# A change to a kernel

A Trainium2 kernel in raw Bass. Each change is traced through the code before it is run; then its result is given, and at the end why.

## The inputs

From the reference program:

~~~python
kernel_name = 'mk_conv_preact_d4_conv_nchw16_02b452'
~~~

The reference program's inputs, by name, type and shape:

~~~text
x: float32 [4, 16, 512, 512]
L0_conv_blk1_w1: float32 [1, 3, 5, 5]
L0_conv_blk1_b1: float32 [1]
L0_conv_blk1_w2: float32 [1, 3, 5, 5]
L0_conv_blk1_b2: float32 [1]
L0_conv_blk1_w3: float32 [1, 3, 5, 5]
L0_conv_blk1_b3: float32 [1]
L0_conv_blk1_a: float32 []
L0_conv_blk1_b: float32 []
L0_conv_blk1_c: float32 []
L0_conv_blk2_w1: float32 [1, 3, 5, 5]
L0_conv_blk2_b1: float32 [1]
L0_conv_blk2_w2: float32 [1, 3, 5, 5]
L0_conv_blk2_b2: float32 [1]
L0_conv_blk2_w3: float32 [1, 3, 5, 5]
L0_conv_blk2_b3: float32 [1]
L0_conv_blk2_a: float32 []
L0_conv_blk2_b: float32 []
L0_conv_blk2_c: float32 []
L1_conv_weight_int8: float32 [16, 16, 3, 3]
L1_conv_scale_weight: float32 [16]
L1_conv_bias: float32 [16]
L3_conv_w_real: float32 [16, 16, 3, 3]
L3_conv_w_imag: float32 [16, 16, 3, 3]
L3_conv_b_real: float32 [16]
L3_conv_b_imag: float32 [16]
~~~

## The kernel

This version passes the check below. Parts that the changes do not touch are left out, as marked.

~~~python
from contextlib import ExitStack
from dataclasses import dataclass
import numpy as np
import concourse.bass as bass
from concourse import mybir
F32 = mybir.dt.float32
F16 = mybir.dt.float16
ALU = mybir.AluOpType
ACT = mybir.ActivationFunctionType
AX = mybir.AxisListType
NB, NC, NH, NW = 4, 16, 512, 512
PAD = 8
# ... lines 13 to 25 left out
def constants():
# ... lines 27 to 57 left out
        r, ch = p // 16, p % 16
# ... lines 59 to 105 left out
    hcs = np.zeros((128, 4, 32), np.float32)
    hcs[:, :, 0:3] = np.stack([np.ones((128, 4)), np.cos(th * h), np.sin(th * h)], 2)
    c["hcs"] = hcs
    sn = np.zeros(NW)
# ... lines 110 to 117 left out
        self.sem, self.n = sem, 0
# ... lines 119 to 122 left out
def dram(t, off, ap):
    return bass.AP(tensor=t.tensor, offset=t.offset + off, ap=ap)
def over(t, dims):
    return bass.AP(tensor=t.tensor, offset=t.offset, ap=[list(t.ap[0])] + dims)
# ... lines 127 to 129 left out
class Kernel:
    def __init__(self, nc, top, a, k, out):
        self.nc, self.top, self.a, self.k, self.out = nc, top, a, k, out
# ... lines 133 to 136 left out
        self.x2 = nc.dram_tensor("x2", (NB, 128, NC, 4, NW), F32).ap()
        self.x3 = nc.dram_tensor("x3", (NB, 128, NC, 4, NW), F32).ap()
        self.wtab = nc.dram_tensor("wtab", (64, 128, 1792), F16).ap()
        self.mom = nc.dram_tensor("mom", (NB, 4, 3, NC, NW), F32).ap()
        sb = self.sb
        self.ones = sb(top, "ones", [128, 128], F32)
# ... lines 143 to 145 left out
        self.wq = sb(top, "wq", [128, 2, 3, 128], F16)
        self.whq = sb(top, "whq", [128, 2, 2, 128], F16)
        self.swq = sb(top, "swq", [128, 2], F32)
        self.bf = sb(top, "bf", [128, NC], F32)
        self.gm = sb(top, "gm", [128, 6, 96], F32)
        self.vm = sb(top, "vm", [48, 2, 6, 48], F16)
        self.sv = sb(top, "sv", [128, 2], F32)
        self.blhs = sb(top, "blhs", [2, 128], F32)
# ... lines 154 to 161 stand in the diff
    def ps(self, ctx, name, shape, dt=F32):
        return ctx.enter_context(self.nc.psum_tensor(name, shape, dt))
    def sem(self, name):
        return self.top.enter_context(self.nc.semaphore(name))
# ... lines 166 to 168 left out
        self.sem = sem
# ... lines 170 to 172 left out
    def step(self, v, ins):
        self.tick(ins)
        v.wait_ge(self.sem, self.tick.n)
        return self.tick.n
# ... lines 177 to 205 left out
def spread_p(p, ch_sem, marks, K, mv, psum, n, s_pe):
    p.wait_ge(ch_sem, marks[0])
    p.matmul(psum[:, 0:n], K.ones[:, :], mv[:, :, 0], start=True, stop=True).then_inc(s_pe, 1)
    p.wait_ge(ch_sem, marks[1])
    p.matmul(psum[:, 0:n], K.ones[:, :], K.f_t[0][:, 0:n], start=True, stop=True).then_inc(s_pe, 1)
def own(v, ch, K, dst, tab, tmp):
    mine = K.pt[:, 8:16]
    each = bass.AP(tensor=mine.tensor, offset=mine.offset, ap=[list(mine.ap[0]), [0, NB], [1, 8]])
    tv = tmp[:, 0:32].rearrange("p (b g) -> p b g", g=8)
    ch.step(v, v.tensor_tensor(tv, tab[:, 0:32].rearrange("p (b g) -> p b g", g=8), each, ALU.mult))
    ch.step(v, v.tensor_reduce(dst, tv, AX.X, ALU.add))
def layer0(K):
    nc, a, k, top = K.nc, K.a, K.k, K.top
    sb, ps, sem = K.sb, K.ps, K.sem
    xs, ys, x, x1 = K.xs, K.ys, K.x, K.x1
    f_t, rstd, ones, pt = K.f_t, K.rstd, K.ones, K.pt
    cscale, cbias, wq, swq, gm, vm, sv, blhs = K.cscale, K.cbias, K.wq, K.swq, K.gm, K.vm, K.sv, K.blhs
    NU = NB * 16
    NG = 8 * NB
    with ExitStack() as ctx:
        xin = [sb(ctx, f"a_x{i}", [128, 2, 2048], F32) for i in range(2)]
# ... lines 227 to 247 left out
        st = sb(ctx, "c_st", [128, 8, 6], F32)
        win = [sb(ctx, "c_w0", [128, 16, RW], F16)]
        with ExitStack() as inner:
# ... lines 251 to 261 left out
            p1 = ps(inner, "p1", [128, 512])
            p3 = ps(inner, "p3", [128, 3, 2, 512])
        win.append(sb(ctx, "c_w1", [128, 16, RW], F16))
        pp = ps(ctx, "c_p", [128, 4, 512])
# ... lines 266 to 274 left out
        c_pe, c_act, c_hi, c_lo, c_pad, c_bn, c_mm, c_ag = (sem("c_" + n) for n in ("pe", "act", "hi", "lo", "pad", "bn", "mm", "ag"))
        w_c, w_f, w_t, w_sel, w_hi = (sem("w_" + n) for n in ("c", "f", "t", "sel", "hi"))
        w_td = [sem(f"w_td{i}") for i in range(2)]
        ch = Chain(a_v)
        mark = {}
        def place(u):
            blk, r = divmod(u, NU)
# ... lines 282 to 286 left out
        def rows(t, u, m, row, chan):
            blk, b, p, half = place(u)
# ... lines 289 to 299 left out
        def xwin(u):
            return xin[u % 2][:, 0, :].rearrange("p (g w) -> p g w", w=NW)
# ... lines 302 to 315 left out
        with nc.Block() as block:
            @block.vector
            def _(v):
# ... lines 319 to 348 left out
                def square():
                    v.wait_ge(w_p, 1)
                    ch.step(v, v.tensor_copy(cc[:, :, :].rearrange("p b d -> p (b d)"), p1[0:96, 0:18]))
                    sq_ = c2[0:27, 8:26].rearrange("p (b d) -> p b d", b=2)
# ... lines 353 to 454 left out
                def table(ht, z):
# ... lines 456 to 467 left out
                    v.tensor_tensor(mwh[z][:, 1], mw[z][:, 1], mwh[z][:, 0], ALU.subtract).then_inc(w_f, 1)
                def halves(u, g):
# ... lines 470 to 479 left out
                    v.scalar_tensor_tensor(lo, tl[:, :], YS, hi, ALU.mult, ALU.subtract).then_inc(c_lo, 1)
                def total(u, g):
                    blk, b, p, half = place(u)
                    n, xw, tl = 4 * u + g, xwin(u), tt_[(4 * u + g) % 3]
                    v.wait_ge(c_act, n + 1)
                    if g == 0:
                        v.wait_ge(c_xd[u % 2], 32 * ((u - NU) // 2 + 1))
                    v.tensor_tensor(xw[:, g, :], tl[:, :], xw[:, g, :], ALU.add).then_inc(c_lo, 1)
                    v.wait_ge(c_lo, n + 1)
# ... lines 489 to 500 stand in the diff
                ch.step(v, v.memset(ones[:, :], 1.0))
                ch.step(v, v.memset(we[:, :, :, :], 0.0))
# ... lines 503 to 513 left out
                for u in range(2 * NU):
                    blk, b, p, half = place(u)
                    for g in range(4):
# ... lines 517 to 523 left out
                        if (u, g) in ((2, 2), (3, 1)):
                            mark["v", u] = ch.n
# ... lines 526 to 533 stand in the diff
                    p.wait_ge(a_v, mark["m", i])
                    p.matmul(ap[:, 0:1], ones[:, :], am[:, :, 0], start=True, stop=True).then_inc(a_p, 1)
                def p1_(i):
                    p.wait_ge(a_v, mark["d", i])
                    p.matmul(ap[:, 1:2], ones[:, :], d0, start=True, stop=True).then_inc(a_p, 1)
                def products(u, g):
                    blk, b, pr, half = place(u)
# ... lines 541 to 598 left out
            def _(s):
# ... lines 600 to 606 left out
                def evict(u, g):
                    blk, b, _, half = place(u)
# ... lines 609 to 612 left out
                    s.activation(tt_[n % 3][:, :], pp[:, n % 4, :], ACT.Tanh,
                                 bias=cbias[:, blk:blk + 1], scale=cscale[:, blk:blk + 1]).then_inc(c_act, 1)
# ... lines 615 to 681 left out
            def _(e):
# ... lines 683 to 695 left out
                def load(u):
                    blk, b, p, half = place(u)
                    src = ys if blk else xs
                    if u >= 2:
                        e.wait_ge(c_pe, 4 * (u - 1))
                    elif u == 1:
                        e.wait_ge(a_v, mark["wc"])
                    if blk:
                        r = 16 * b + 2 * min(7, p + 1) + 2
                        e.wait_ge(c_yd[0], n_ys(r))
                        e.wait_ge(c_yd[1], n_ys(r + 1))
                    else:
                        e.wait_ge(a_sd, n_xs(8 * b + min(7, p + 1) + 1))
                    if u == 0:
                        for g, gp, h8 in ((g, gp, h8) for g in range(4) for gp in range(2) for h8 in range(2)):
                            e.dma_start(win[0][gp + 2 * h8:128:4, 4 * g:4 * g + 4].rearrange("p k w -> p (k w)"),
                                        dram(xs, pair(0, gp, 0, 4 * g) + h8 * (8 * VP - RW), [[CP, 16], [RW, 2], [1, 4 * RW]])).then_inc(c_l0[g // 2], 16)
                        return
                    for gp in (0, 1) if p == 0 else (p + 1,):
                        for h8 in range(2):
                            e.dma_start(win[half][gp % 2 + 2 * h8:128:4].rearrange("p k w -> p (k w)"),
                                        dram(src, pair(b, gp, 0, 16 * half) + h8 * (8 * VP - RW), [[CP, 16], [RW, 2], [1, 16 * RW]])).then_inc(c_ld[half], 16)
# ... lines 718 to 724 stand in the diff
                    for m in range(2):
                        e.dma_start(xwin(u)[m::2], rows(x, u, m, NW, NH * NW)).then_inc(c_xd[u % 2], 16)
                def store_y(u):
                    blk, b, p, half = place(u)
                    e.wait_ge(c_pad, 2 * (u + 1))
                    for j in (0, 2, 1, 3):
                        y = yt[u % 2][32 * j:32 * j + 32].rearrange("p r l w -> p r (l w)")
                        for m, gp, slot in [(0, p, 1), (1, p + 1, 0)] + [(1, 0, 0)] * (p == 0) + [(0, 8, 1)] * (p == 7):
                            e.dma_start(dram(ys, pair(b, gp, slot, 16 * half + j), [[VP, 16], [4 * RW, 4], [1, RW]]), y[m::2]).then_inc(c_yd[u % 2], 16)
                def store_x1(u):
                    e.wait_ge(c_lo, 4 * u + 4)
                    blk, b, p, half = place(u)
                    for m, z in ((m, z) for m in range(2) for z in range(2)):
                        e.dma_start(dram(x1[b], (2 * p + m) * 4 * NW + (2 * half + z) * NW, [[4 * NC * NW, 64], [64 * 4 * NC * NW, 2], [1, NW]]),
                                    xwin(u)[m::2, 2 * z:2 * z + 2]).then_inc(c_1d[u % 2], 16)
# ... lines 740 to 762 left out
                for u in range(2 * NU):
                    blk, b, p, half = place(u)
# ... lines 765 to 783 left out
                for q in range(2):
                    e.wait_ge(c_1d[q], 64 * (NU // 2))
                    e.wait_ge(w_td[q], 16 * 32)
def layer1(K, F):
# ... lines 788 to 795 stand in the diff
        id32 = sb(ctx, "d_id", [128, 128], F32)
        mx = sb(ctx, "d_mx", [128, 2, 32], F32)
        mxt = sb(ctx, "d_mxt", [64, 1], F32)
        mxd = sb(ctx, "d_mxd", [64, 64], F32)
        sm = sb(ctx, "d_sm", [128, 40], F32)
        qm = sb(ctx, "d_qm", [128, 4], F32)
        qr = sb(ctx, "d_qr", [128, 4], F32)
        qb = sb(ctx, "d_qb", [128, 4], F32)
# ... lines 804 to 811 stand in the diff
        sx = sb(ctx, "d_sx", [128, 4, NW], F32)
        sq_ = sb(ctx, "d_sq", [128, 4, NW + 2], F16)
        qs = sb(ctx, "d_qs", [128, 2, 4], F32)
# ... lines 815 to 823 stand in the diff
        mark = {}
        with nc.Block() as block:
            @block.vector
            def _(v):
# ... lines 828 to 834 stand in the diff
                    v.wait_ge(d_c, i + 1)
                    v.tensor_scalar(q, q, 127.0, -127.0, ALU.min, ALU.max).then_inc(d_q, 1)
                def measure(n):
                    i, j = divmod(n, 4)
                    b, g = divmod(i, 16)
                    s = st[b % 2]
                    v.wait_ge(d_x, n + 1)
                    if (g, j) == (0, 0) and b >= 2:
                        v.wait_ge(d_ag, b - 1)
                    v.bn_stats(s[:, 4 * g + j, :], xin[i % NXD][:, j, :]).then_inc(d_bn, 1)
# ... lines 845 to 865 stand in the diff
                ch.step(v, v.tensor_scalar(sm[:, 1:2], sm[:, 0:1], 1.0 / 128, None, ALU.mult))
                ch.step(v, v.reciprocal(sm[:, 2:3], sm[:, 1:2]))
                ch.step(v, v.tensor_scalar(rstd[:, 0:32], rstd[:, 0:32], sm[:, 2:3], None, ALU.mult))
                ch.step(v, v.tensor_tensor(sm[:, 3:4], swq[:, 0:1], sm[:, 1:2], ALU.mult))
                own(v, ch, K, qm[:, :], mean, tmp)
                own(v, ch, K, qr[:, :], rstd, tmp)
                ch.step(v, v.scalar_tensor_tensor(qb[:, :], qm[:, :], -1.0, qr[:, :], ALU.mult, ALU.mult))
                mark["ready"] = ch.n
# ... lines 874 to 886 stand in the diff
                    for n in range(4 * i, 4 * i + 4):
# ... lines 888 to 890 left out
                measure(NT - 1)
# ... lines 892 to 908 stand in the diff
            @block.tensor
            def _(p):
                def halo(i):
                    h = hq[i % 3]
                    p.wait_ge(d_hd[i % 3], 128 * (i // 3 + 1))
                    if i >= 2:
                        p.wait_ge(d_x, 4 * (i - 1))
                    for jj in range(2):
                        for dx in range(2):
                            for wl in range(2):
# ... lines 919 to 925 stand in the diff
                    for j in range(4):
# ... lines 927 to 942 stand in the diff
                    p.wait_ge(d_v, mark[m])
# ... lines 944 to 957 stand in the diff
                    if i >= NR:
                        s.wait_ge(d_c, i - NR + 1)
                    s.activation(tq[i % NR][:, :, :], xin[i % NXD][:, :, :], ACT.Identity, bias=qb[:, b:b + 1], scale=qr[:, b:b + 1]).then_inc(d_n, 1)
                def whole(i):
                    t = tq[i % NR][:, :, :]
                    s.wait_ge(d_n, i + 1)
                    s.activation(t, t, ACT.Identity, bias=up[:, 0:1]).then_inc(d_r, 1)
                def small(i):
                    s.wait_ge(d_r, i + 1)
                    if i >= NQ:
                        s.wait_ge(d_pe, 4 * (i - NQ + 1))
                        s.wait_ge(d_h, i - NQ + 2)
                    s.activation(qt[i % NQ][:, :, 1:NW + 1], tq[i % NR][:, :, :], ACT.Identity, bias=down[:, 0:1]).then_inc(d_c, 1)
# ... lines 971 to 977 stand in the diff
                    if 0 <= i + 1 < NI:
# ... lines 979 to 986 stand in the diff
                q.memset(sx[:, :, :], 0.0).then_inc(d_z, 1)
                q.memset(up[:, :], MAGIC).then_inc(d_z, 1)
                q.memset(down[:, :], -MAGIC).then_inc(d_z, 1)
# ... lines 990 to 995 stand in the diff
            def _(e):
                def item(t, i):
                    b, g = divmod(i, 16)
                    return dram(t[b], g * 512 * NW, [[4 * NW, 128], [1, 4 * NW]])
                def load(i):
                    if i >= NXD:
# ... lines 1002 to 1007 stand in the diff
                def load_seams():
                    e.wait_ge(d_z, 1)
                    for b in range(NB):
                        for s_, row, j in ((0, 127, 1), (1, 0, 0)):
                            e.dma_start(sx[32 * b + 16 * s_:32 * b + 16 * s_ + 16, j:j + 3, :].rearrange("p a w -> p (a w)"),
                                        dram(K.x1[b], (row * NC * 4 + s_) * NW, [[4 * NW, 16], [1, 3 * NW]])).then_inc(d_sl, 16)
                def halo(i):
                    b, g = divmod(i, 16)
                    if i >= 3:
                        e.wait_ge(d_h, i - 2)
                    else:
                        e.wait_ge(d_z, 8 + 2 * NQ)
                    if g == 0:
                        e.wait_ge(d_v, mark["seam_q"])
                    if g < 15:
                        e.wait_ge(d_q, i + 2)
                    else:
                        e.wait_ge(d_q, i + 1)
                    above = qt[(i - 1) % NQ][112:128] if g else sq_[32 * b:32 * b + 16]
                    below = qt[(i + 1) % NQ][0:16] if g < 15 else sq_[32 * b + 16:32 * b + 32]
                    for z in range(2):
                        for t in range(2):
                            for s_, src in enumerate((above, below)):
                                p0 = 64 * z + 32 * t + 16 * s_
                                e.dma_start(hq[i % 3][p0:p0 + 16].rearrange("p a w -> p (a w)")[:, 0:2 * (NW + 2) - t],
                                            src[:, 2 * z:2 * z + 2].rearrange("p a w -> p (a w)")[:, t:]).then_inc(d_hd[i % 3], 16)
                e.dma_start(id32[:, :], k["id32"]).then_inc(d_id, 16)
# ... lines 1035 to 1037 left out
                e.dma_start(F.cs[:, :, :, :], dram(k["cs"], 0, [[0, 128], [1, 1024]])).then_inc(F.sem, 16)
                e.dma_start(F.hil[:, :, :, :, :], k["hil"]).then_inc(F.sem, 16)
                e.dma_start(F.phi[:, :, :], k["phi"]).then_inc(F.sem, 16)
                e.dma_start(F.id16[:, :], k["id16"]).then_inc(F.sem, 16)
                e.dma_start(F.bmov[:, :], k["bmov"].rearrange("a b c -> a (b c)")).then_inc(F.sem, 16)
                for i in range(NI + 2):
                    if i < NI:
                        halo(i)
                    if i >= 2:
# ... lines 1047 to 1066 stand in the diff
        vl = [sb(ctx, f"e_vl{i}", [128, 2, 4, NW], F16) for i in range(2)]
        st = [sb(ctx, f"e_st{i}", [128, 4, 6], F32) for i in range(2)]
        mo = [sb(ctx, f"e_mo{i}", [128, NW], F32) for i in range(2)]
        mv3 = sb(ctx, "e_mv", [128, 64, 2], F32)
# ... lines 1071 to 1080 stand in the diff
            return max(0, 128 * j - 8), min(512, 128 * j + 136)
# ... lines 1082 to 1094 stand in the diff
                        v.scalar_tensor_tensor(xi[:, hb, :], po[:, n % 3, :], 1.0 / (17 * GS), xi[:, hb, :], ALU.mult, ALU.add).then_inc(e_x, 1)
                        for h_ in ([hb - 1] if hb else []) + ([3] if hb == 3 else []):
                            v.wait_ge(e_x, 4 * i + h_ + 1)
                            if h_ == 0 and i >= 2:
                                v.wait_ge(e_ag, i - 1)
                            v.bn_stats(s[:, h_, :], xi[:, h_, :]).then_inc(e_bn, 1)
                    v.wait_ge(e_bn, 4 * (i + 1))
                    v.bn_aggr(mv3[:, i, :], s[:, :, :].rearrange("p a b -> p (a b)")).then_inc(e_ag, 1)
                bias = over(K.bf[:, :], [[0, NB], [1, NC]])
                two = over(mean[:, :], [[1, 32], [0, 2]])
                v3, v2 = nb[:, :].rearrange("p (b c) -> p b c", c=NC), nb[:, :].rearrange("p (t c) -> p t c", c=2)
# ... lines 1106 to 1111 stand in the diff
                    if 1 <= z <= NI:
                        second(z - 1)
                v.wait_ge(e_ag, NI)
                m3 = mv3[:, :, 0].rearrange("p (b c) -> p b c", c=NC)
                ch.step(v, v.tensor_tensor(m3, m3, bias, ALU.add))
                mark["sum"] = spread_v(v, ch, K, mv3, pv[:, 0, :], 64, e_p, 0)
                mi, vi = mean[:, :].rearrange("p (g c) -> p g c", c=2), f_t[1][:, :].rearrange("p (g c) -> p g c", c=2)
# ... lines 1119 to 1127 left out
                mark["rt"] = root(v, ch, e_rt, 1, ve, sq, r0, t, f_t[0][:, 0:32], rstd[:, 0:32], EPS5)
                ch.step(v, v.tensor_scalar(rstd[:, 0:32], rstd[:, 0:32], GS, None, ALU.mult))
            @block.tensor
            def _(p):
                def first(i):
                    h = hl[i % 3]
# ... lines 1134 to 1140 stand in the diff
                            p.wait_ge(e_vl, 3 * (i - 1) + wb)
                        for hb in range(4):
                            c0, c1 = cols(hb)
                            for l in range(2):
                                t = p.matmul(pg[:, c0:c1], h[:, l, hb, 128 * wb:128 * wb + 128], band[:, c0 - 128 * hb + 8:c1 - 128 * hb + 8],
                                             start=(hb == 0 and l == 0), stop=(hb == 3 and l == 1), skip_group_check=True)
                        t.then_inc(e_pv, 1)
                def second(i):
# ... lines 1149 to 1151 left out
                    for hb in range(4):
                        n = 4 * i + hb
                        pg = po[:, n % 3, :]
                        if n >= 3:
                            p.wait_ge(e_x, n - 2)
                        for wb in range(4):
                            c0, c1 = cols(wb)
                            for l in range(2):
                                t = p.matmul(pg[:, c0:c1], v[:, l, wb, 128 * hb:128 * hb + 128], band[:, c0 - 128 * wb + 8:c1 - 128 * wb + 8],
                                             start=(wb == 0 and l == 0), stop=(wb == 3 and l == 1), skip_group_check=True)
                        t.then_inc(e_po, 1)
                def third(i):
                    p.wait_ge(e_x, 4 * i + 4)
# ... lines 1165 to 1171 stand in the diff
                    if z < NI:
                        first(z)
# ... lines 1174 to 1179 left out
                spread_p(p, e_v, mark["sum"], K, mv3, pv[:, 0, :], 64, e_p)
            @block.scalar
            def _(s):
# ... lines 1183 to 1197 stand in the diff
                        s.wait_ge(e_pv, n + 1)
                        if wb == 0 and i >= 2:
                            s.wait_ge(e_po, 4 * (i - 1))
                        s.activation(vl[i % 2][:, 0, wb, :], pv[:, wb, :], ACT.Copy, scale=1.0 / 17).then_inc(e_vh, 1)
                        if wb == 0:
                            if i >= 2:
                                s.wait_ge(e_v0l, i - 1)
                            s.activation(v0[i % 2][:, :], pv[:, 0, :], ACT.Copy, scale=1.0 / 17).then_inc(e_v0, 1)
                def third(i):
                    s.wait_ge(e_pm, i + 1)
                    if i >= 2:
# ... lines 1209 to 1215 stand in the diff
                        first(z)
                    if z + 2 < NI:
                        prepare(z + 2)
                    if z >= 2:
                        third(z - 2)
                root_step(s, e_v, mark["rt"], e_rt, f_t[2][:, 0:32], f_t[3][:, 0:32])
            @block.gpsimd
# ... lines 1223 to 1231 stand in the diff
                    q.tensor_tensor(vl[z % 2][:, 1, 0, :], v0[z % 2][:, :], vl[z % 2][:, 0, 0, :], ALU.subtract).then_inc(e_v0l, 1)
                    if z + 2 < NI:
                        prepare(z + 2)
            @block.sync
            def _(e):
                def plane(t, i):
# ... lines 1238 to 1266 stand in the diff
    nc, k, out = K.nc, K.k, K.out
    sb, ps, sem = K.sb, K.ps, K.sem
    f_t, rstd, mean, pt = K.f_t, K.rstd, K.mean, K.pt
    gm, vm, sv, blhs, x3, mom = K.gm, K.vm, K.sv, K.blhs, K.x3, K.mom
    cs, ci, hil, phi, id16, bmov = F.cs, F.ci, F.hil, F.phi, F.id16, F.bmov
    NXF, LAG = 20, 6
    NI = NB + 64 * NB
    passes = ((0, 0), (1, 0), (0, 1))
    with ExitStack() as ctx:
# ... lines 1276 to 1278 left out
        xin = [sb(ctx, f"f_x{i}", [128, NW], F32) for i in range(NXF)]
        gt = [sb(ctx, f"f_g{i}", [128, NW], F32) for i in range(3)]
        hl = [sb(ctx, f"f_hl{i}", [128, 2, NB, 2, 256], F16) for i in range(3)]
# ... lines 1282 to 1285 left out
        wq = [w[:, 384:768].rearrange("p (l f n) -> p l f n", l=2, f=3) for w in wt]
# ... lines 1287 to 1297 left out
        io = [sem(f"f_io{i}") for i in range(NXF)]
        sl = [sem(f"f_sl{b}") for b in range(NB)]
# ... lines 1300 to 1304 left out
        ch = Chain(f_v)
        mark = {}
# ... lines 1307 to 1323 left out
        with nc.Block() as block:
            @block.vector
            def _(v):
                def sums(i):
                    xi = part(i, 0)
# ... lines 1329 to 1333 left out
                def low(i):
                    n, h = item(i)[2], place(i)[0]
                    v.wait_ge(f_hi, i + 1)
                    v.tensor_tensor(h[0:n, 1, :, 0:256], par(gt[i % 3][0:n, :]), h[0:n, 0, :, 0:256], ALU.subtract).then_inc(f_lo, 1)
# ... lines 1338 to 1356 left out
                def finish(i):
                    b, ht, n, is_sum = item(i)
                    a0, a1, xi = y0[i % 3], t1[i % 3], xin[i % NXF]
# ... lines 1360 to 1381 left out
                mark["ready"] = ch.step(v, v.scalar_tensor_tensor(fm[:, :, :], fm[:, :, :], -1.0, fr[:, :, :], ALU.mult, ALU.mult))
# ... lines 1383 to 1400 left out
            def _(p):
                def turn(i):
                    n, h = item(i)[2], place(i)[0]
                    tv = tp[:, :].rearrange("p (z n) -> p z n", n=128)
# ... lines 1405 to 1517 left out
            def _(s):
                def normal(i):
# ... lines 1520 to 1527 left out
                    s.activation(gt[i % 3][0:n, :], source(i)[0:n, :], ACT.Identity,
                                 bias=fm[0:n, v, b:b + 1], scale=fr[0:n, v, b:b + 1]).then_inc(f_g, 1)
# ... lines 1530 to 1535 left out
                def turn(i):
                    n = item(i)[2]
                    tv = tp[:, :].rearrange("p (z n) -> p z n", n=128)
# ... lines 1539 to 1564 left out
                def mix(i):
# ... lines 1566 to 1569 left out
                    for z in range(2):
                        s.activation(y0[i % 3][0:n, z], P[0:n, 0, 256 * z:256 * z + 256], ACT.Identity,
                                     bias=k_[0:n, 6 + z:7 + z], scale=inv(i)).then_inc(f_y0, 1)
# ... lines 1573 to 1607 left out
            def _(e):
                def load(i):
                    b, ht, n, is_sum = item(i)
                    if is_sum:
                        if b >= 2:
                            e.wait_ge(f_g, b - 1)
                        for z in range(4):
                            e.dma_start(part(b, z)[0:48, :], dram(mom[b, z], 0, [[NW, 48], [1, NW]])).then_inc(sl[b], 16)
                        return
                    if i >= NB + NXF:
                        e.wait_ge(io[i % NXF], 32 * ((i - NB) // NXF))
                    elif i >= 12:
                        e.wait_ge(f_g, NB)
                    e.dma_start(xin[i % NXF][:, :], dram(x3[b], 512 * (ht % 16) * NW + ht // 16 * NW, [[4 * NW, 128], [1, NW]])).then_inc(io[i % NXF], 16)
# ... lines 1622 to 1647 left out
                for i in range(NXF):
                    e.wait_ge(io[i], 32 * len([r for r in range(NB, NI) if r % NXF == i]))
@dataclass
class Tables:
    sem: object
    cs: object
    ci: object
    hil: object
# ... lines 1656 to 1661 stand in the diff
        layer0(K)
        F = Tables(
            sem=K.sem("f_const"),
            cs=K.sb(top, "f_cs", [128, 2, 2, 256], F32),
            ci=K.sb(top, "f_ci", [128, 2, 2, 256], F32),
            hil=K.sb(top, "f_hil", [128, 2, 2, 2, 260], F16),
# ... lines 1668 to 1676 stand in the diff
    from concourse.bass_utils import run_bass_kernel_spmd
    nc = bacc.Bacc("TRN2", target_bir_lowering=False, num_devices=1)
# ... lines 1679 to 1690 left out
~~~

## The check

Each version is built for the chip and then run in the instruction-level simulator with its race detector on. The run must end, and the outputs must be finite and agree with the reference within bounds. A version can fail by a data race, a semaphore race, a deadlock, NaN or inf, wrong values, a read of memory that it has not written, or a refusal by the build. The simulator fills memory that was never written with NaN and refuses most reads of bytes that still belong to an earlier tile.

## Change 1, to the kernel above

~~~diff
--- before.py
+++ after.py
@@ -154,8 +154,8 @@
         self.mean = sb(top, "mean", [128, 64], F32)
         self.rstd = sb(top, "rstd", [128, 64], F32)
         self.f_t = [sb(top, f"f_t{i}", [128, 64], F32) for i in range(6)]
-        self.x1min = sb(top, "x1min", [128, 64], F32)
-        self.x1max = sb(top, "x1max", [128, 64], F32)
+        self.x1min = sb(top, "x1min", [128, 256], F32)
+        self.x1max = sb(top, "x1max", [128, 256], F32)
         self.mv1 = sb(top, "mv1", [128, 32, 2], F32)
     def sb(self, ctx, name, shape, dt):
         return ctx.enter_context(self.nc.sbuf_tensor(name, shape, dt))
@@ -489,12 +489,13 @@
                     if g == 0 and half == 0 and u > NU:
                         v.wait_ge(c_ag, (u - NU) // 2)
                     v.bn_stats(st[:, 4 * half + g, :], xw[:, g, :]).then_inc(c_bn, 1)
-                def extremes(u):
+                def extremes(u, g):
+                    c = 4 * (u - NU) + g
+                    v.tensor_reduce(K.x1max[:, c:c + 1], xwin(u)[:, g, :], AX.X, ALU.max).then_inc(c_mm, 1)
+                    v.tensor_reduce(K.x1min[:, c:c + 1], xwin(u)[:, g, :], AX.X, ALU.min).then_inc(c_mm, 1)
+                def gather(u):
                     blk, b, p, half = place(u)
                     r = u - NU
-                    flat = xwin(u).rearrange("p g w -> p (g w)")
-                    v.tensor_reduce(K.x1max[:, r:r + 1], flat, AX.X, ALU.max).then_inc(c_mm, 1)
-                    v.tensor_reduce(K.x1min[:, r:r + 1], flat, AX.X, ALU.min).then_inc(c_mm, 1)
                     if half == 1:
                         v.wait_ge(c_bn, 4 * (r + 1))
                         v.bn_aggr(K.mv1[:, r // 2, :], st[:, :, :].rearrange("p a b -> p (a b)")).then_inc(c_ag, 1)
@@ -526,8 +527,10 @@
                         if table_of(u) is not None and g % 2 == 0:
                             table(table_of(u), g // 2)
                         (total if blk else halves)(u, g)
+                        if blk:
+                            extremes(u, g)
                     if blk:
-                        extremes(u)
+                        gather(u)
             @block.tensor
             def _(p):
                 def p0(i):
@@ -718,7 +721,7 @@
                 def load_res(u):
                     r = u - NU
                     if r >= 2:
-                        e.wait_ge(c_mm, 2 * (r - 1))
+                        e.wait_ge(c_mm, 8 * (r - 1))
                         e.wait_ge(c_1d[u % 2], 64 * (r // 2))
                     else:
                         e.wait_ge(a_lo, NG - 1 + u % 2)
@@ -788,8 +791,8 @@
     nc, k = K.nc, K.k
     sb, ps, sem = K.sb, K.ps, K.sem
     f_t, rstd, mean, ones, pt = K.f_t, K.rstd, K.mean, K.ones, K.pt
-    swq, wq, whq = K.swq, K.wq, K.whq
-    NXD, NQ, NR, AHEAD = 10, 6, 3, 7
+    swq, wq, whq, xin, d_io = K.swq, K.wq, K.whq, F.ring, F.io
+    NXD, NQ, NR, AHEAD = len(F.ring), 6, 3, 7
     NI = NB * 16
     NT = 4 * NI
     with ExitStack() as ctx:
@@ -804,8 +807,7 @@
         up = sb(ctx, "d_up", [128, 1], F32)
         down = sb(ctx, "d_down", [128, 1], F32)
         pp = ps(ctx, "d_pp", [128, 8, 512])
-        p1 = pp[:, 0, :]
-        xin = [sb(ctx, f"d_x{i}", [128, 4, NW], F32) for i in range(NXD)]
+        p1, p2 = pp[:, 0, :], pp[:, 1, :]
         tq = [sb(ctx, f"d_t{i}", [128, 4, NW], F32) for i in range(NR)]
         qt = [sb(ctx, f"d_q{i}", [128, 4, NW + 2], F16) for i in range(NQ)]
         hq = [sb(ctx, f"d_h{i}", [128, 2, NW + 2], F16) for i in range(3)]
@@ -815,9 +817,8 @@
         qv = sb(ctx, "d_qv", [128, 2], F32)
         st = [sb(ctx, f"d_st{i}", [128, 64, 6], F32) for i in range(2)]
         mv = sb(ctx, "d_mv", [128, NB, 2], F32)
-        d_io = [sem(f"d_io{i}") for i in range(NXD)]
         d_hd = [sem(f"d_hd{i}") for i in range(3)]
-        d_sl, d_sn, d_sr, d_sc, d_z, d_c = (sem("d_" + n) for n in ("sl", "sn", "sr", "sc", "z", "c"))
+        d_sl, d_z, d_c, d_m = (sem("d_" + n) for n in ("sl", "z", "c", "m"))
         d_id, d_v, d_p, d_rt, d_n, d_r, d_q, d_h, d_pe, d_x, d_bn, d_ag = (
             sem("d_" + n) for n in ("idl", "v", "p", "rt", "n", "r", "q", "h", "pe", "x", "bn", "ag"))
         ch = Chain(d_v)
@@ -828,7 +829,10 @@
                 def close(n):
                     i, j = divmod(n, 4)
                     xj = xin[i % NXD][:, j, :]
-                    v.wait_ge(d_pe, n + 1)
+                    if i < 2:
+                        v.wait_ge(d_h, i + 1)
+                    else:
+                        v.wait_ge(d_pe, n + 1)
                     v.scalar_tensor_tensor(xj, pp[:, 4 * (i % 2) + j, :], sm[:, 3:4], xj, ALU.mult, ALU.add).then_inc(d_x, 1)
                 def clip(i):
                     q = qt[i % NQ][:, :, :].rearrange("p a w -> p (a w)")
@@ -845,21 +849,21 @@
                     if (g, j) == (15, 3):
                         v.wait_ge(d_bn, n + 1)
                         v.bn_aggr(mv[:, b, :], s[:, :, :].rearrange("p a b -> p (a b)")).then_inc(d_ag, 1)
+                for t_, (tab, op, sg) in enumerate(((K.x1max, ALU.max, 1.0), (K.x1min, ALU.min, -1.0))):
+                    tv = tab[:, :].rearrange("p (u h) -> p u h", h=8)
+                    ch.step(v, v.tensor_reduce(mx[:, t_, :], tv, AX.X, op))
+                    mark["mx"] = ch.step(v, v.tensor_scalar(mx[:, t_, :], mx[:, t_, :], sg, None, ALU.mult))
                 mark["sum1"] = spread_v(v, ch, K, K.mv1, p1, 32, d_p, 0)
+                v.wait_ge(d_id, 16)
+                v.wait_ge(d_m, 1)
+                ch.step(v, v.tensor_reduce(mxt[:, :], p2[0:64, 0:128], AX.X, ALU.max))
+                mark["mxd"] = ch.step(v, v.tensor_scalar(mxd[:, :], id32[0:64, 0:64], mxt[:, 0:1], None, ALU.mult))
                 ve, sq, r0, t = (z[:, 0:32] for z in f_t[2:6])
                 mark["rt1"] = root(v, ch, d_rt, 1, ve, sq, r0, t, f_t[1][:, 0:32], rstd[:, 0:32], EPS5)
-                for t_, (tab, op, sg) in enumerate(((K.x1max, ALU.max, 1.0), (K.x1min, ALU.min, -1.0))):
-                    tv = tab[:, :].rearrange("p (u h) -> p u h", h=2)
-                    ch.step(v, v.tensor_reduce(mx[:, t_, :], tv, AX.X, op))
-                    mark["mx"] = ch.step(v, v.tensor_scalar(mx[:, t_, :], mx[:, t_, :], sg, None, ALU.mult))
-                v.wait_ge(d_id, 16)
-                v.wait_ge(d_p, 3)
-                ch.step(v, v.tensor_reduce(mxt[:, :], p1[0:64, 0:128], AX.X, ALU.max))
-                mark["mxd"] = ch.step(v, v.tensor_scalar(mxd[:, :], id32[0:64, 0:64], mxt[:, 0:1], None, ALU.mult))
                 tmp, big = f_t[0], f_t[1]
-                v.wait_ge(d_p, 4)
-                ch.step(v, v.tensor_tensor(big[:, 0:32], p1[:, 0:32], mean[:, 0:32], ALU.subtract))
-                ch.step(v, v.tensor_tensor(big[:, 32:64], p1[:, 32:64], mean[:, 0:32], ALU.add))
+                v.wait_ge(d_m, 2)
+                ch.step(v, v.tensor_tensor(big[:, 0:32], p2[:, 0:32], mean[:, 0:32], ALU.subtract))
+                ch.step(v, v.tensor_tensor(big[:, 32:64], p2[:, 32:64], mean[:, 0:32], ALU.add))
                 for z in range(2):
                     ch.step(v, v.tensor_tensor(big[:, 32 * z:32 * z + 32], big[:, 32 * z:32 * z + 32], rstd[:, 0:32], ALU.mult))
                 ch.step(v, v.tensor_reduce(sm[:, 0:1], big[:, 0:64], AX.X, ALU.max))
@@ -874,13 +878,18 @@
                 for z, own_q in enumerate((qr, qb)):
                     ch.step(v, v.tensor_tensor(qs[:, z, :], own_q[:, :], pt[:, 46:50], ALU.mult))
                 mark["seam"] = ch.step(v, v.tensor_reduce(qv[:, :], qs[:, :, :], AX.X, ALU.add))
-                clip(0), clip(1)
-                v.wait_ge(d_sc, 1)
-                q = sq_[:, :, :].rearrange("p a w -> p (a w)")
-                ch.step(v, v.tensor_scalar(q, q, 127.0, -127.0, ALU.min, ALU.max))
+                v.wait_ge(d_sl, 128)
+                v.wait_ge(d_z, 3)
+                s4 = sx[:, :, :].rearrange("p a w -> p (a w)")
+                q4 = sq_[:, :, :].rearrange("p a w -> p (a w)")
+                ch.step(v, v.tensor_scalar(s4, s4, qv[:, 0:1], qv[:, 1:2], ALU.mult, ALU.add))
+                ch.step(v, v.tensor_scalar(s4, s4, up[:, 0:1], None, ALU.add))
+                ch.step(v, v.tensor_scalar(sq_[:, :, 1:NW + 1], sx[:, :, :], down[:, 0:1], None, ALU.add))
+                v.wait_ge(d_z, 5)
+                ch.step(v, v.tensor_scalar(q4, q4, 127.0, -127.0, ALU.min, ALU.max))
                 for j, s_ in ((0, 1), (3, 0)):
                     mark["seam_q"] = ch.step(v, v.tensor_scalar(sq_[:, j, :], sq_[:, j, :], pt[:, 44 + s_:45 + s_], None, ALU.mult))
-                clip(2)
+                clip(0), clip(1), clip(2)
                 for i in range(NI):
                     if i + 3 < NI:
                         clip(i + 3)
@@ -892,17 +901,16 @@
                 w8, rhs = pt[:, 16:24], f_t[0]
                 v.wait_ge(d_ag, NB)
                 ch.step(v, v.tensor_scalar(mv[:, :, 0], mv[:, :, 0], swq[:, 1:2], None, ALU.add))
-                for b in range(NB):
-                    mark["own1"] = ch.step(v, v.tensor_scalar(rhs[:, 8 * b:8 * b + 8], w8, mv[:, b, 0:1], None, ALU.mult))
-                v.wait_ge(d_p, 5)
+                each, r4 = over(w8, [[0, NB], [1, 8]]), rhs[:, 0:32].rearrange("p (b g) -> p b g", g=8)
+                mark["own1"] = ch.step(v, v.tensor_tensor(r4, over(mv[:, :, :], [[2, NB], [0, 8]]), each, ALU.mult))
+                v.wait_ge(d_p, 3)
                 ch.step(v, v.tensor_copy(mean[:, 0:32], p1[:, 0:32]))
                 own(v, ch, K, qm[:, :], mean, f_t[1])
                 ch.step(v, v.tensor_tensor(qm[:, :], mv[:, :, 0], qm[:, :], ALU.subtract))
                 ch.step(v, v.tensor_tensor(qm[:, :], qm[:, :], qm[:, :], ALU.mult))
                 ch.step(v, v.tensor_tensor(qm[:, :], qm[:, :], mv[:, :, 1], ALU.add))
-                for b in range(NB):
-                    mark["own2"] = ch.step(v, v.tensor_scalar(rhs[:, 8 * b:8 * b + 8], w8, qm[:, b:b + 1], None, ALU.mult))
-                v.wait_ge(d_p, 6)
+                mark["own2"] = ch.step(v, v.tensor_tensor(r4, over(qm[:, :], [[1, NB], [0, 8]]), each, ALU.mult))
+                v.wait_ge(d_p, 4)
                 ch.step(v, v.tensor_copy(f_t[1][:, 0:32], p1[:, 0:32]))
                 mark["rt2"] = root(v, ch, d_rt, 2, ve, sq, r0, t, f_t[1][:, 0:32], rstd[:, 0:32], EPS5)
                 ch.step(v, v.tensor_scalar(rstd[:, 0:32], rstd[:, 0:32], GS, None, ALU.mult))
@@ -919,7 +927,7 @@
                                 for z in range(2):
                                     q = slice(64 * z, 64 * z + 64)
                                     t = p.matmul(pp[:, 4 * (i % 2) + 2 * z + jj, :], whq[q, wl, dx, :], h[q, jj, 2 * dx:2 * dx + NW],
-                                                 start=(dx == 0 and wl == 0), stop=False, tile_position=(64 * z, 0))
+                                                 start=(i >= 2 and dx == 0 and wl == 0), stop=(i < 2 and dx == 1 and wl == 1), tile_position=(64 * z, 0))
                     t.then_inc(d_h, 1)
                 def tiles(i):
                     p.wait_ge(d_q, i + 1)
@@ -927,16 +935,18 @@
                         for dx in range(3):
                             for wl in range(2):
                                 t = p.matmul(pp[:, 4 * (i % 2) + j, :], wq[:, wl, dx, :], qt[i % NQ][:, j, dx:dx + NW],
-                                             start=False, stop=(dx == 2 and wl == 1))
+                                             start=(i < 2 and dx == 0 and wl == 0), stop=(i >= 2 and dx == 2 and wl == 1))
                         t.then_inc(d_pe, 1)
-                spread_p(p, d_v, mark["sum1"], K, K.mv1, p1, 32, d_p)
                 p.wait_ge(d_id, 16)
                 p.wait_ge(d_v, mark["mx"])
-                p.transpose(p1[0:64, 0:128], mx[:, :, :].rearrange("p a b -> p (a b)"), id32[:, :]).then_inc(d_p, 1)
+                p.transpose(p2[0:64, 0:128], mx[:, :, :].rearrange("p a b -> p (a b)"), id32[:, :]).then_inc(d_m, 1)
+                spread_p(p, d_v, mark["sum1"], K, K.mv1, p1, 32, d_p)
                 p.wait_ge(d_v, mark["mxd"])
-                p.matmul(p1[:, 0:64], ones[0:64, :], mxd[:, :], start=True, stop=True).then_inc(d_p, 1)
+                p.matmul(p2[:, 0:64], ones[0:64, :], mxd[:, :], start=True, stop=True).then_inc(d_m, 1)
                 p.wait_ge(d_v, mark["ready"])
-                for i in range(NI):
+                tiles(0), tiles(1)
+                halo(0), halo(1)
+                for i in range(2, NI):
                     halo(i)
                     tiles(i)
                 for m in ("own1", "own2"):
@@ -944,14 +954,6 @@
                     p.matmul(p1[:, 0:32], ones[:, :], f_t[0][:, 0:32], start=True, stop=True).then_inc(d_p, 1)
             @block.scalar
             def _(s):
-                def seam():
-                    s.wait_ge(d_sl, 128)
-                    s.wait_ge(d_v, mark["seam"])
-                    s.activation(sx[:, :, :], sx[:, :, :], ACT.Identity, bias=qv[:, 1:2], scale=qv[:, 0:1]).then_inc(d_sn, 1)
-                    s.wait_ge(d_sn, 1)
-                    s.activation(sx[:, :, :], sx[:, :, :], ACT.Identity, bias=up[:, 0:1]).then_inc(d_sr, 1)
-                    s.wait_ge(d_sr, 1)
-                    s.activation(sq_[:, :, 1:NW + 1], sx[:, :, :], ACT.Identity, bias=down[:, 0:1]).then_inc(d_sc, 1)
                 def scale_in(i):
                     b, g = divmod(i, 16)
                     s.wait_ge(d_io[i % NXD], 32 * (i // NXD) + 16)
@@ -971,7 +973,7 @@
                 ve, sq = (z[:, 0:32] for z in f_t[2:4])
                 root_step(s, d_v, mark["rt1"], d_rt, ve, sq)
                 s.wait_ge(d_v, mark["ready"])
-                s.wait_ge(d_z, 8 + 2 * NQ)
+                s.wait_ge(d_z, 5 + 2 * NQ)
                 for i in range(-2, NI):
                     if i + 2 < NI:
                         scale_in(i + 2)
@@ -979,8 +981,6 @@
                         whole(i + 1)
                     if i >= 0:
                         small(i)
-                    if i == 1:
-                        seam()
                 root_step(s, d_v, mark["rt2"], d_rt, ve, sq)
             @block.gpsimd
             def _(q):
@@ -990,6 +990,7 @@
                 for t in [sq_] + qt:
                     q.memset(t[:, :, 0:1], 0.0).then_inc(d_z, 1)
                     q.memset(t[:, :, NW + 1:NW + 2], 0.0).then_inc(d_z, 1)
+                q.wait_ge(d_v, mark["ready"])
                 for t in hq:
                     q.memset(t[:, :, :], 0.0).then_inc(d_z, 1)
             @block.sync
@@ -1002,6 +1003,12 @@
                         e.wait_ge(d_io[i % NXD], 32 * (i // NXD))
                         e.wait_ge(d_bn, 4 * (i - NXD + 1))
                     e.dma_start(xin[i % NXD][:, :, :].rearrange("p a w -> p (a w)"), item(K.x1, i)).then_inc(d_io[i % NXD], 16)
+                def load_plane(i):
+                    r = NI + i
+                    e.wait_ge(d_io[r % NXD], 32 * (r // NXD))
+                    e.wait_ge(d_bn, 4 * (r - NXD + 1))
+                    e.dma_start(xin[r % NXD][:, :, :].rearrange("p a w -> p (a w)"),
+                                dram(K.x2[0], 4 * i * NW, [[4 * NC * NW, 128], [1, 4 * NW]])).then_inc(d_io[r % NXD], 16)
                 def store(i):
                     e.wait_ge(d_x, 4 * (i + 1))
                     e.dma_start(item(K.x2, i), xin[i % NXD][:, :, :].rearrange("p a w -> p (a w)")).then_inc(d_io[i % NXD], 16)
@@ -1047,20 +1054,23 @@
                         store(i - 2)
                     if i + AHEAD < NI:
                         load(i + AHEAD)
+                    elif i < NI:
+                        load_plane(i + AHEAD - NI)
                 for i in range(NXD):
                     e.wait_ge(d_io[i], 32 * len([r for r in range(NI) if r % NXD == i]))
-def layer2(K):
+def layer2(K, F):
     nc, k = K.nc, K.k
     sb, ps, sem = K.sb, K.ps, K.sem
     f_t, rstd, mean = K.f_t, K.rstd, K.mean
     x2, x3, mom = K.x2, K.x3, K.mom
-    NXE = 8
+    xin, e_io = F.ring, F.io
+    NXE = len(xin)
     NI = NB * NC
+    R0, AHEAD = NB * 16, 7
     with ExitStack() as ctx:
         band = sb(ctx, "e_band", [128, 144], F16)
         hcs = sb(ctx, "e_hcs", [128, 4, 32], F32)
         nb = sb(ctx, "e_nb", [128, NI], F32)
-        xin = [sb(ctx, f"e_x{i}", [128, 4, NW], F32) for i in range(NXE)]
         gt = [sb(ctx, f"e_g{i}", [128, 4, NW], F32) for i in range(2)]
         hl = [sb(ctx, f"e_hl{i}", [128, 2, 4, NW], F16) for i in range(3)]
         v0 = [sb(ctx, f"e_v0{i}", [128, NW], F32) for i in range(2)]
@@ -1071,10 +1081,10 @@
         pv = ps(ctx, "e_pv", [128, 4, 512])
         po = ps(ctx, "e_po", [128, 3, 512])
         pm = ps(ctx, "e_pm", [128, 512])
-        e_io = [sem(f"e_io{i}") for i in range(NXE)]
         e_ms = [sem(f"e_ms{i}") for i in range(2)]
         e_c, e_v, e_p, e_rt, e_g, e_hi, e_lo, e_pv, e_vh, e_v0, e_v0l, e_vl, e_po, e_x, e_bn, e_ag, e_pm, e_mo = (
             sem("e_" + n) for n in ("c", "v", "p", "rt", "g", "hi", "lo", "pv", "vh", "v0", "v0l", "vl", "po", "x", "bn", "ag", "pm", "mo"))
+        e_l0 = sem("e_l0")
         ch = Chain(e_v)
         mark = {}
         def cols(j):
@@ -1082,13 +1092,17 @@
         with nc.Block() as block:
             @block.vector
             def _(v):
+                def low():
+                    for hb in range(4):
+                        v.wait_ge(e_hi, hb + 1)
+                        v.tensor_tensor(hl[0][:, 1, hb], gt[0][:, hb], hl[0][:, 0, hb], ALU.subtract).then_inc(e_l0, 1)
                 def first(i):
                     for wb in range(1, 4):
                         n = 4 * i + wb
                         v.wait_ge(e_vh, n + 1)
                         v.scalar_tensor_tensor(vl[i % 2][:, 1, wb, :], pv[:, wb, :], 1.0 / 17, vl[i % 2][:, 0, wb, :], ALU.mult, ALU.subtract).then_inc(e_vl, 1)
                 def second(i):
-                    xi, s = xin[i % NXE], st[i % 2]
+                    xi, s = xin[(R0 + i) % NXE], st[i % 2]
                     for hb in range(4):
                         n = 4 * i + hb
                         v.wait_ge(e_po, n + 1)
@@ -1106,6 +1120,7 @@
                 ch.step(v, v.tensor_copy(v2, two))
                 ch.step(v, v.tensor_tensor(v3, bias, v3, ALU.subtract))
                 mark["nb"] = ch.step(v, v.tensor_tensor(v2, v2, over(rstd[:, :], [[1, 32], [0, 2]]), ALU.mult))
+                low()
                 for z in range(NI + 2):
                     if z < NI:
                         first(z)
@@ -1134,7 +1149,7 @@
                     for wb in range(4):
                         pg = pv[:, wb, :]
                         if wb == 0:
-                            p.wait_ge(e_lo, i + 1)
+                            p.wait_ge(*((e_lo, i) if i else (e_l0, 4)))
                             if i:
                                 p.wait_ge(e_v0, i)
                         elif i:
@@ -1165,7 +1180,7 @@
                     if i:
                         p.wait_ge(e_mo, i)
                     for hb in range(4):
-                        t = p.matmul(pm[32 * hb:32 * hb + 32, :], hcs[:, hb, :], xin[i % NXE][:, hb, :], start=True, stop=True, tile_position=(0, 32 * hb))
+                        t = p.matmul(pm[32 * hb:32 * hb + 32, :], hcs[:, hb, :], xin[(R0 + i) % NXE][:, hb, :], start=True, stop=True, tile_position=(0, 32 * hb))
                     t.then_inc(e_pm, 1)
                 p.wait_ge(e_c, 32)
                 for z in range(NI + 2):
@@ -1183,15 +1198,23 @@
                 def prepare(i):
                     b, c = divmod(i, NC)
                     t_ = 8 * b + c // 2
-                    xi, g, h = xin[i % NXE], gt[i % 2], hl[i % 3]
-                    s.wait_ge(e_io[i % NXE], 32 * (i // NXE) + 16)
+                    xi, g, h = xin[(R0 + i) % NXE], gt[i % 2], hl[i % 3]
+                    s.wait_ge(e_io[(R0 + i) % NXE], 32 * ((R0 + i) // NXE) + 16)
                     if i >= 2:
-                        s.wait_ge(e_lo, i - 1)
+                        s.wait_ge(*((e_lo, i - 2) if i > 2 else (e_l0, 4)))
                     s.activation(g[:, :, :], xi[:, :, :], ACT.Identity, bias=nb[:, i:i + 1], scale=rstd[:, t_:t_ + 1]).then_inc(e_g, 1)
-                    s.wait_ge(e_g, i + 1)
+                    s.wait_ge(e_g, i + 4)
                     if i >= 3:
                         s.wait_ge(e_pv, 4 * (i - 2))
                     s.activation(h[:, 0], g[:, :, :], ACT.Copy).then_inc(e_hi, 1)
+                def prepare_first():
+                    s.wait_ge(e_io[R0 % NXE], 32 * (R0 // NXE) + 16)
+                    for hb in range(5):
+                        if hb < 4:
+                            s.activation(gt[0][:, hb], xin[R0 % NXE][:, hb], ACT.Identity, bias=nb[:, 0:1], scale=rstd[:, 0:1]).then_inc(e_g, 1)
+                        if hb:
+                            s.wait_ge(e_g, hb)
+                            s.activation(hl[0][:, 0, hb - 1], gt[0][:, hb - 1], ACT.Copy).then_inc(e_hi, 1)
                 def first(i):
                     for wb in range(4):
                         n = 4 * i + wb
@@ -1209,7 +1232,7 @@
                         s.wait_ge(e_ms[i % 2], 48 * (i // 2))
                     s.activation(mo[i % 2][:, :], pm[:, :], ACT.Copy).then_inc(e_mo, 1)
                 s.wait_ge(e_v, mark["nb"])
-                prepare(0)
+                prepare_first()
                 prepare(1)
                 for z in range(NI + 2):
                     if z < NI:
@@ -1223,9 +1246,8 @@
             def _(q):
                 def prepare(i):
                     h = hl[i % 3]
-                    q.wait_ge(e_hi, i + 1)
+                    q.wait_ge(e_hi, i + 4)
                     q.tensor_tensor(h[:, 1], gt[i % 2][:, :, :], h[:, 0], ALU.subtract).then_inc(e_lo, 1)
-                prepare(0)
                 prepare(1)
                 for z in range(NI):
                     q.wait_ge(e_v0, z + 1)
@@ -1238,29 +1260,28 @@
                     b, c = divmod(i, NC)
                     return dram(t[b], 4 * c * NW, [[4 * NC * NW, 128], [1, 4 * NW]])
                 def load(i):
+                    r = R0 + i
+                    e.wait_ge(e_io[r % NXE], 32 * (r // NXE))
                     if i >= NXE:
-                        e.wait_ge(e_io[i % NXE], 32 * (i // NXE))
                         e.wait_ge(e_ag, i - NXE + 1)
-                    e.dma_start(xin[i % NXE][:, :, :].rearrange("p a w -> p (a w)"), plane(x2, i)).then_inc(e_io[i % NXE], 16)
+                    e.dma_start(xin[r % NXE][:, :, :].rearrange("p a w -> p (a w)"), plane(x2, i)).then_inc(e_io[r % NXE], 16)
                 def store(i):
                     b, c = divmod(i, NC)
                     e.wait_ge(e_x, 4 * i + 4)
                     e.wait_ge(e_pm, i + 1)
-                    e.dma_start(plane(x3, i), xin[i % NXE][:, :, :].rearrange("p a w -> p (a w)")).then_inc(e_io[i % NXE], 16)
+                    e.dma_start(plane(x3, i), xin[(R0 + i) % NXE][:, :, :].rearrange("p a w -> p (a w)")).then_inc(e_io[(R0 + i) % NXE], 16)
                     e.wait_ge(e_mo, i + 1)
                     for t in range(3):
                         e.dma_start(mom[b, :, t, c, :], mo[i % 2][t:t + 97:32, :]).then_inc(e_ms[i % 2], 16)
-                for i in range(4):
-                    load(i)
                 e.dma_start(band[:, :], k["band"]).then_inc(e_c, 16)
                 e.dma_start(hcs[:, :, :], k["hcs"]).then_inc(e_c, 16)
                 for z in range(NI + 2):
                     if z >= 2:
                         store(z - 2)
-                    if z + 4 < NI:
-                        load(z + 4)
+                    if AHEAD <= z + 6 < NI:
+                        load(z + 6)
                 for i in range(NXE):
-                    e.wait_ge(e_io[i], 32 * (NI // NXE))
+                    e.wait_ge(e_io[i], 32 * len([r for r in range(R0 + NI) if r % NXE == i]))
                 for i in range(2):
                     e.wait_ge(e_ms[i], 48 * (NI // 2))
 def layer3(K, F):
@@ -1656,6 +1677,8 @@
     phi: object
     id16: object
     bmov: object
+    ring: list
+    io: list
 def build(nc, a, k, out):
     with ExitStack() as top:
         K = Kernel(nc, top, a, k, out)
@@ -1668,9 +1691,13 @@
             phi=K.sb(top, "f_phi", [128, 64, 128], F16),
             id16=K.sb(top, "f_id", [128, 128], F16),
             bmov=K.sb(top, "f_bm", [2, 512], F32),
+            ring=[],
+            io=[K.sem(f"d_io{i}") for i in range(10)],
         )
-        layer1(K, F)
-        layer2(K)
+        with ExitStack() as two:
+            F.ring.extend(K.sb(two, f"d_x{i}", [128, 4, NW], F32) for i in range(10))
+            layer1(K, F)
+            layer2(K, F)
         layer3(K, F)
 def kernel(**inputs):
     import concourse.bacc as bacc
~~~

### Trace

1. The hunks in order.
   - x1min/x1max grow to 256 columns. `extremes(u, g)` runs per group and `gather(u)` does the aggregation. `load_res` waits c_mm 8*(r-1).
   - layer1: ring and semaphores come from F. p2 is PSUM bank 1 and d_m is new. `close` waits d_h for i < 2. The max chain moves ahead of the root.
   - The seam arithmetic moves to vector; own1/own2 become broadcast `tensor_tensor`; d_p thresholds become 3 and 4.
   - PE: items 0 and 1 run tiles first, halo second, with new start/stop flags.
   - Scalar waits d_z 5+2*NQ, the hq memsets wait for ready, and `load_plane` is added.
   - layer2: shared ring with index R0+i, e_l0, `low`, `prepare_first`, shifted e_g/e_hi/e_lo counts, new load schedule.
   - build: ring scope `two`, ten semaphores.

2. Extremes. Column c = 4*(u-NU)+g; the last is 4*63+3 = 255, inside 256. `total` waits c_lo n+1 before `bn_stats`, so the in-place add of group g has landed before the reduces read it. Each u adds 8 to c_mm. load_res at r=2 waits 8, all of r=0, the former holder of the slot; at r=63 it waits 496, all of r=0..61. The `bn_stats` of that slot sits ahead of the last reduces on the strict FIFO vector queue. Layer 1 groups by h=8: 256/8 = 32 pairs of halves times four groups, matching mv1's r // 2. Closed.

3. The max chain. Vector makes mx first, then sum1; PE transposes first (waits d_id 16 and mx), then runs `spread_p`. The orders agree, so no cycle. d_m: transpose gives 1, the `ones` matmul gives 2, and vector waits 1 and 2. The PE overwrite of p2 waits mark["mxd"], after the read of p2. d_p: spread gives 2, own1 gives 3, own2 gives 4; the waits say 3 and 4. p1 is bank 0 and p2 bank 1, so transpose and spread share no bank. `big` is f_t[1] only after the root has used it.

4. Seam on vector. It needs qv (mark seam, stepped), d_sl 128 (4*2*16 = 128), and up/down. Pool's d_z order is sx 1, up 2, down 3, sq_ edge columns 4 and 5, six qt give 17, three hq give 20. The wait 3 covers up and down; sq_ columns 1..NW are written before the wait 5, but the memsets touch columns 0 and NW+1 only; the whole-row clip follows wait 5. Scalar's 5+12 = 17 covers qt. The sync halo's 8+12 = 20 covers hq. Does the new ready wait on Pool make a cycle? ready is reached with no d_z wait ahead of it, and id32's DMA opens the sync queue. The call of `load_seams` is in left-out lines; the old halo(0) already needed seam_q, which already needed d_sl, so it stands ahead of the loop. Closed.

5. PE order for items 0 and 1. tiles(0) needs d_q 1, tiles(1) d_q 2. Vector gives d_q 1..3 by clip(0..2) before its loop; these need d_c 3 from scalar, whose scale_in(4) needs d_c 2. No dependence on halo there. sync halo(0) needs d_q 2, halo(1) d_q 3, halo(2) d_q 4, which is clip(3), the first act of the vector loop. close(0) needs d_h 1: halo(0)'s DMAs are already issued. halo(2) on PE needs d_x 4, that is close(0) to close(3). sync halo(3) needs d_q 5, clip(4) after close(3), and d_h 1. small(6) needs d_pe 4 and d_h 2. Every link points backward.

6. Flags. tiles(0): start at dx=0, wl=0 on banks 0..3, full 512 columns and 128 partitions, no stop. halo(0): start False, and per bank the last matmul (dx=1, wl=1) stops. The Trainium skill's PSUM page says a matmul without `first_mm` adds where the bit is set, and the start matmul set every bit of the bank; the sum is complete. Could the halo's two row tiles meet in one bank? z=0 writes banks 0,1 and z=1 banks 2,3. For i=2, halo starts and tiles stop, as before. TensorE matmuls complete in program order, so d_h implies the tiles too; `close` reads complete sums.

7. own1/own2. `over(mv, [[2, NB], [0, 8]])` gives mv[:, b, 0] eight times; `over(w8, [[0, NB], [1, 8]])` repeats the weights; r4 is 4 by 8 in f_t[0]. Same products as the loops.

8. `load_plane`. It runs at i=57..63 for planes 0..6, r=64..70. r=64: slot 4, wait 192 = six loads and six stores (items 4..54); store(54) was issued at i=56. r=70: slot 0, wait 224, store(60) issued at i=62. d_bn 4*(r-9) covers the statistics of the old item; r=70 needs 244, items 0..60.
   Does the plane read x2 before it is written? Plane i of image 0 takes rows from items 0..15. Sync passed load(20)..load(25), which waited 64 on slots 0..5, covering items 10..15, and load(10)..load(19) covered 0..9. The DMA page requires the completion wait before a dependent DMA, and these are full counts. Closed.

9. End of layer 1. Slots 4..9 wait 192, already seen before the plane loads added 16. Slots 0..3 wait 224: slot 0 already seen, slots 1..3 receive nothing else. No count is met by a wrong increment.

10. Ring in layer 2. Item 0: slot 4, wait 32*6+16 = 208, matching 192 plus the plane load. load(7) at z=1: r=71, slot 1, wait 224. load(10) at z=4: slot 4, wait 224 = 192+16 load+16 store(0), and e_ag 1. Item 63: r=127, slot 7, 12 earlier uses, wait 384. Final waits count range(128). At z, sync blocks on store(z-2), while loads through z+5 are out and prepare needs z+2. No cycle.

11. Shifted counts. `prepare_first` raises e_g and e_hi to 4; item i then makes them i+4, as waited. e_lo is i after item i, since Pool starts at 1. Reuse of gt: item 2 waits e_l0 4, item 3 waits e_lo 1, item 63 waits 61, each the reader of two items earlier. PE item 0 waits e_l0 4, item i waits e_lo i. `low` waits e_hi hb+1, and scalar had waited e_g hb+1 before that copy, so both operands have landed. hl[0] is first used there. Vector's `low` waits on scalar, which waits only on nb, marked earlier.

12. Space and names. The ring is 80 KiB; layer 1 already had those ten tiles. Layer 2 gains 16 KiB over roughly 100 KiB of visible tiles and tables, far below the limit. Semaphores fall in number, since all were opened in top. `two` closes after layer 2's full store waits, so layer 3 may take the bytes.

13. Weighing. No fault was found. The riskiest new access is the plane load of x2 inside layer 1, closed by `e.wait_ge(d_io[i % NXD], 32 * (i // NXD))` in loads 10..25; next is the reversed accumulation, closed by the whole-bank start in tiles. The left-out lines leave some doubt. The forecast is that the check is met.

Verdict before the run: it passes the check (chance of passing: 88 in 100).

### Result

The version passed the check. It also gave the right result on a Trainium2 chip.

## Why change 1 passed

A near version failed with a semaphore race:

~~~text
SemaphoreRace: Pool (I-80407) increments semaphore 181:e_lo from 4 to 5 and is not ordered after PE (I-73940)'s wait for it >= 4, which can be met by DVE (I-72287) (incremented it to 1), DVE (I-72289) (incremented it to 2), DVE (I-72291) (incremented it to 3), DVE (I-72293) (incremented it to 4) and also by DVE (I-72287) (incremented it to 1), DVE (I-72289) (incremented it to 2), DVE (I-72291) (incremented it to 3) and this update: on hardware the wait may pass after either.
~~~

From that version to this one:

~~~diff
--- before.py
+++ after.py
@@ -1085,4 +1085,5 @@
         e_c, e_v, e_p, e_rt, e_g, e_hi, e_lo, e_pv, e_vh, e_v0, e_v0l, e_vl, e_po, e_x, e_bn, e_ag, e_pm, e_mo = (
             sem("e_" + n) for n in ("c", "v", "p", "rt", "g", "hi", "lo", "pv", "vh", "v0", "v0l", "vl", "po", "x", "bn", "ag", "pm", "mo"))
+        e_l0 = sem("e_l0")
         ch = Chain(e_v)
         mark = {}
@@ -1095,5 +1096,5 @@
                     for hb in range(4):
                         v.wait_ge(e_hi, hb + 1)
-                        v.tensor_tensor(hl[0][:, 1, hb], gt[0][:, hb], hl[0][:, 0, hb], ALU.subtract).then_inc(e_lo, 1)
+                        v.tensor_tensor(hl[0][:, 1, hb], gt[0][:, hb], hl[0][:, 0, hb], ALU.subtract).then_inc(e_l0, 1)
                 def first(i):
                     for wb in range(1, 4):
@@ -1149,5 +1150,5 @@
                         pg = pv[:, wb, :]
                         if wb == 0:
-                            p.wait_ge(e_lo, i + 4)
+                            p.wait_ge(*((e_lo, i) if i else (e_l0, 4)))
                             if i:
                                 p.wait_ge(e_v0, i)
@@ -1201,5 +1202,5 @@
                     s.wait_ge(e_io[(R0 + i) % NXE], 32 * ((R0 + i) // NXE) + 16)
                     if i >= 2:
-                        s.wait_ge(e_lo, i + 2)
+                        s.wait_ge(*((e_lo, i - 2) if i > 2 else (e_l0, 4)))
                     s.activation(g[:, :, :], xi[:, :, :], ACT.Identity, bias=nb[:, i:i + 1], scale=rstd[:, t_:t_ + 1]).then_inc(e_g, 1)
                     s.wait_ge(e_g, i + 4)
~~~

It could most easily have broken at item 0's low half. Vector now makes it in `low` with four increments, while Pool makes items 1 onward.

In the near version both engines raised `e_lo`, and PE waited `e_lo, i + 4`. Pool's item 1 waits only `q.wait_ge(e_hi, i + 4)`, that is 5. Scalar's `prepare(1)` supplies that without waiting for `low`, since `if i >= 2` skips it. So three DVE increments plus Pool's could meet PE's wait of 4 before Vector's fourth subtraction, the one for `hl[0][:, 1, 3]`. The message says this: the wait "can be met by" four DVE updates, or three "and this update". The differing lines that decide it are `.then_inc(e_l0, 1)` and the waits on it by PE and scalar.

Now `e_l0` is raised by Vector alone and `e_lo` by Pool alone. `p.wait_ge(*((e_lo, i) if i else (e_l0, 4)))` can therefore be met in one way only. Scalar's item 2 likewise waits `(e_l0, 4)`, and later items `e_lo, i - 2`.

The deciding rule comes from the message: a wait must not be reachable by different sets of increments. The chip run was also right.

The trace in hindsight. Step 11 decided it with the right counts (`e_lo` i, `e_l0` 4). It tied `e_lo` to Pool ("since Pool starts at 1") but never listed every engine that raises each semaphore, so the real risk was closed only in passing, and step 13 ranked the plane load first.

Step 11 is false at "which waits only on nb": `prepare_first` also waits `e_io` of slot 4 for 32 * 6 + 16 = 208, and `e_g`. No cycle follows, because layer 1's `load_plane` issues that load.

Steps 3 and 4 rest partly on left-out lines (`spread_v`, `root`, the call of `load_seams`). Step 12's "roughly 100 KiB" is an estimate that leaves out the ring. Its "far below the limit" is too strong: the printed top-level tiles, tables and layer 2 tiles (about 108 KiB) and the 80 KiB ring make about 188 KiB per partition, against the about 208 KiB that the Trainium skill's SBUF page gives as usable. The pass settles those doubts for the check, including the order of tiles before halo in step 6.

To carry over. When a change moves one item's work to another engine, list for each semaphore every engine that increments it, and test whether a wait could be met by the second engine's increment in place of the first's last one.
